# A change to a kernel

A Trainium2 kernel in Tile. Each change is traced through the code before it is run; then its result is given, and at the end why.

## The inputs

From the reference program:

~~~python
kernel_name = 'mk_xattn_seq_d4_seqx_r8_47b00c'
~~~

The reference program's inputs, by name, type and shape:

~~~text
x: float32 [16, 56, 256]
ctx_1024: float32 [16, 1500, 128]
pos_1xS: int32 [1, 56]
mask_BxS2_bk0: bool [16, 1500]
mask_BxS_ik0: int32 [16, 56]
L0_xattn_W_mem: float32 [256, 128]
L0_xattn_W_gate: float32 [256, 512]
L0_xattn_b_gate: float32 [256]
L0_xattn_norm_w: float32 [256]
L1_xattn_ln_q_g: float32 [256]
L1_xattn_ln_q_b: float32 [256]
L1_xattn_Wq: float32 [256, 1024]
L1_xattn_Wkv: float32 [128, 2048]
L1_xattn_Wo: float32 [1024, 256]
L1_xattn_attn_gate: float32 [1]
L1_xattn_ln_ff_g: float32 [256]
L1_xattn_ln_ff_b: float32 [256]
L1_xattn_W1: float32 [256, 1024]
L1_xattn_W2: float32 [1024, 256]
L1_xattn_ff_gate: float32 [1]
L2_xattn_ln_in_w: float32 [256]
L2_xattn_ln_post_attn_w: float32 [256]
L2_xattn_ln_post_cross_w: float32 [256]
L2_xattn_v_qkv: float32 [256, 768]
L2_xattn_l_qkv: float32 [256, 768]
L2_xattn_v_dense: float32 [256, 256]
L2_xattn_l_dense: float32 [256, 256]
L2_xattn_cq_w: float32 [256, 128]
L2_xattn_ckv_w: float32 [128, 256]
L2_xattn_cdense_w: float32 [128, 256]
L2_xattn_v_gate: float32 [256, 688]
L2_xattn_v_up: float32 [256, 688]
L2_xattn_v_down: float32 [688, 256]
L2_xattn_l_gate: float32 [256, 688]
L2_xattn_l_up: float32 [256, 688]
L2_xattn_l_down: float32 [688, 256]
L3_xattn_ln_q_g: float32 [256]
L3_xattn_ln_q_b: float32 [256]
L3_xattn_Wq: float32 [256, 1024]
L3_xattn_Wkv: float32 [128, 2048]
L3_xattn_Wo: float32 [1024, 256]
L3_xattn_attn_gate: float32 [1]
L3_xattn_ln_ff_g: float32 [256]
L3_xattn_ln_ff_b: float32 [256]
L3_xattn_W1: float32 [256, 1024]
L3_xattn_W2: float32 [1024, 256]
L3_xattn_ff_gate: float32 [1]
~~~

## The kernel

This version passes the check below.

~~~python
from contextlib import ExitStack
from functools import partial
import concourse.bass as bass
import concourse.tile as tile
from concourse import mybir
from concourse.masks import make_identity
from concourse._compat import with_exitstack
F32 = mybir.dt.float32
BF16 = mybir.dt.bfloat16
I32 = mybir.dt.int32
U32 = mybir.dt.uint32
U8 = mybir.dt.uint8
AF = mybir.ActivationFunctionType
ALU = mybir.AluOpType
AX = mybir.AxisListType
PSUM = bass.MemoryType.PSUM
B, N, M = 16, 56, 1500
D, DM = 256, 128
G = 4
NG = B // G
T = G * N
NT = G // 2
TP = 2 * N
NC, CP = 12, 125
H = 16
R = H * N
UW = 4 * N
FFI = 1024
I2 = 688
NF2 = 6
BIG = 1.0e30
VEC = {
    n: 2 * i
    for i, n in enumerate(
        [
            "L1_ln_q_g", "L1_ln_q_b", "L1_ln_ff_g", "L1_ln_ff_b",
            "L2_ln_in_w", "L2_ln_post_cross_w", "L2_ln_post_attn_w",
            "L3_ln_q_g", "L3_ln_q_b", "L3_ln_ff_g", "L3_ln_ff_b",
        ]
    )
}
GATE = {"L1_attn": 0, "L1_ff": 1, "L3_attn": 2, "L3_ff": 3}
@with_exitstack
def tile_kernel(ctx: ExitStack, tc: tile.TileContext, a, layers=4, groups=NG):
    nc = tc.nc
    const = ctx.enter_context(tc.tile_pool(name="const", bufs=1))
    wpool = ctx.enter_context(tc.tile_pool(name="w", bufs=4))
    kpool = ctx.enter_context(tc.tile_pool(name="ctxp", bufs=2))
    big = ctx.enter_context(tc.tile_pool(name="big", bufs=2))
    ppool = ctx.enter_context(tc.tile_pool(name="pp", bufs=3))
    spool = ctx.enter_context(tc.tile_pool(name="sums", bufs=2))
    xpool = ctx.enter_context(tc.tile_pool(name="xp", bufs=2))
    small = ctx.enter_context(tc.tile_pool(name="small", bufs=12))
    ps_s = ctx.enter_context(tc.tile_pool(name="ps_s", bufs=3, space=PSUM))
    ps_t = ctx.enter_context(tc.tile_pool(name="ps_t", bufs=1, space=PSUM))
    ps_o = ctx.enter_context(tc.tile_pool(name="ps_o", bufs=2, space=PSUM))
    ps_m = ctx.enter_context(tc.tile_pool(name="ps_m", bufs=2, space=PSUM))
    def psum(pool, tag):
        return pool.tile([128, 512], F32, tag=tag, name=tag)
    def mm():
        return psum(ps_m, "mm")
    def stat(w):
        return small.tile([128, w], F32, tag="stat", name="stat", padded_shape=[128, 16])
    def load_kt(b):
        kt = kpool.tile([DM, M], F32, tag="kt", name="kt")
        nc.sync.dma_start(kt, a["ctxT"][b])
        return kt
    def load_kv(b):
        kv = kpool.tile([CP, NC, DM], F32, tag="kv", name="kv")
        nc.sync.dma_start(kv, a["ctx"][b])
        return kv
    def room(name):
        return ppool.tile([128, NC * UW], F32, tag="x", name=name)
    def load_w(*parts, tag="w", bufs=None):
        w = wpool.tile([128, 2048], F32, tag=tag, bufs=bufs, name=tag)
        got, at = [], 0
        for src, c, f in parts:
            view = w[:, at : at + c * f].rearrange("p (c f) -> p c f", c=c)
            rows = src.shape[0]
            full = rows // 128
            nc.sync.dma_start(
                view[:, :full, :], src[: full * 128, :].rearrange("(c p) f -> p c f", p=128)
            )
            if rows % 128:
                nc.sync.dma_start(view[: rows % 128, full, :], src[full * 128 :, :])
            got.append(view)
            at += c * f
        return got
    xs = []
    for gi in range(groups):
        x = const.tile([TP, NT, D], F32, name=f"x{gi}")
        nc.sync.dma_start(x, a["x"][gi * T : (gi + 1) * T, :].rearrange("(i p) d -> p i d", p=TP))
        xs.append(x)
    ident = const.tile([128, 128], F32, name="ident")
    make_identity(nc, ident)
    hm = const.tile([128, 24], F32, name="hm")
    nc.sync.dma_start(hm, a["head_masks"])
    m_self, m_cross = hm[:, 0:8], hm[:, 8:24]
    causal = const.tile([TP, N], F32, name="causal")
    nc.sync.dma_start(causal, a["causal"])
    vecs = const.tile([128, 22], F32, name="vecs")
    nc.sync.dma_start(vecs, a["vecs"])
    gates = const.tile([128, 4], F32, name="gates")
    nc.sync.dma_start(gates, a["gates"].to_broadcast([128, 4]))
    nc.scalar.activation(gates, gates, AF.Tanh)
    nw_b = const.tile([TP, D], F32, name="nw_b")
    nc.sync.dma_start(nw_b, a["norm_w"].to_broadcast([TP, D]))
    bg_b = const.tile([TP, D], F32, name="bg_b")
    nc.sync.dma_start(bg_b, a["b_gate"].to_broadcast([TP, D]))
    eps5 = const.tile([128, 1], F32, name="eps5")
    nc.vector.memset(eps5, 1e-5)
    eps6 = const.tile([128, 1], F32, name="eps6")
    nc.vector.memset(eps6, 1e-6)
    mask8 = const.tile([CP, B, NC], U8, name="mask8")
    nc.sync.dma_start(mask8, a["mask_k"])
    mcol = const.tile([CP, B, NC], F32, name="mcol")
    nc.vector.tensor_scalar(mcol, mask8, BIG, -BIG, ALU.mult, ALU.add)
    ones = const.tile([CP, 128], F32, name="ones")
    nc.vector.memset(ones, 1.0)
    vm = const.tile([128, B, N], BF16, name="vm")
    nvm = const.tile([128, B, N], BF16, name="nvm")
    tt = room("tt").bitcast(I32)
    nc.sync.dma_start(tt[:, : B * N], a["token_types"].to_broadcast([128, B * N]))
    is1 = room("is1")
    nc.vector.tensor_scalar(is1[:, : B * N], tt[:, : B * N], 1.0, None, ALU.is_equal)
    is1v = is1[:, : B * N].rearrange("p (b n) -> p b n", b=B)
    nc.vector.memset(vm, 0.0)
    nc.vector.tensor_mul(vm[:, :, : N - 1], is1v[:, :, : N - 1], is1v[:, :, 1:])
    nc.vector.tensor_scalar(nvm, vm, -1.0, 1.0, ALU.mult, ALU.add)
    rope = const.tile([TP, 32], F32, name="rope")
    tab = const.tile([N, 33], F32, name="tab")
    nc.sync.dma_start(tab, a["rope_table"])
    posi = const.tile([N, N], I32, name="posi")
    nc.sync.dma_start(posi, a["positions"].to_broadcast([N, N]))
    posf = const.tile([N, N], F32, name="posf")
    nc.vector.tensor_copy(posf, posi)
    wrap = const.tile([N, N], F32, name="wrap")
    nc.vector.tensor_scalar(wrap, posf, 0.0, float(N), ALU.is_lt, ALU.mult)
    nc.vector.tensor_add(posf, posf, wrap)
    nc.vector.tensor_scalar(posf, posf, 0.0, float(N - 1), ALU.max, ALU.min)
    pick = const.tile([N, 2, N], F32, name="pick")
    for i in range(2):
        nc.vector.tensor_scalar(pick[:, i, :], posf, tab[:, 32:33], None, ALU.is_equal)
    rp = mm()
    nc.tensor.matmul(
        rp[:TP, :32], pick.rearrange("p i n -> p (i n)"), tab[:, 0:32], start=True, stop=True
    )
    nc.vector.tensor_copy(rope, rp[:TP, :32])
    def scalar_copy(out, in_, scale=1.0):
        nc.scalar.activation(out, in_, AF.Copy, scale=scale)
    def to_T(xn):
        p = mm()
        for c in range(2):
            for i in range(NT):
                nc.tensor.transpose(
                    p[:, c * T + i * TP : c * T + (i + 1) * TP],
                    xn[:, i, c * 128 : (c + 1) * 128],
                    ident[:TP, :TP],
                )
        return p[:, : 2 * T].rearrange("p (c t) -> p c t", c=2)
    def layernorm_T(x, g, b):
        st = stat(NT * 6)[:TP]
        mv = stat(NT * 2)[:TP]
        for i in range(NT):
            nc.vector.bn_stats(st[:, i * 6 : i * 6 + 6], x[:, i, :])
            nc.vector.bn_aggr(mv[:, i * 2 : i * 2 + 2], st[:, i * 6 : i * 6 + 6])
        rstd = stat(NT)[:TP]
        nc.scalar.activation(
            rstd, mv.rearrange("p (i s) -> p i s", s=2)[:, :, 1], AF.Sqrt, bias=eps5[:TP]
        )
        nc.vector.reciprocal(rstd, rstd)
        xn = xpool.tile([TP, NT, D], F32, tag="xn", name="xn")
        for i in range(NT):
            nc.vector.tensor_scalar(
                xn[:, i, :], x[:, i, :], mv[:, 2 * i : 2 * i + 1], rstd[:, i : i + 1],
                ALU.subtract, ALU.mult,
            )
        p = to_T(xn)
        xT = xpool.tile([128, 2, T], F32, tag="xT", bufs=5, name="xT")
        gc, bc = VEC[g], VEC[b]
        for c in range(2):
            nc.vector.tensor_scalar(
                xT[:, c, :], p[:, c, :], vecs[:, gc + c : gc + c + 1],
                vecs[:, bc + c : bc + c + 1], ALU.mult, ALU.add,
            )
        return xT
    def rms_rstd(x):
        ss = stat(NT)[:TP]
        sq = xpool.tile([TP, NT, D], F32, tag="xn", name="sq")
        for i in range(NT):
            nc.scalar.activation(sq[:, i, :], x[:, i, :], AF.Square, accum_out=ss[:, i : i + 1])
        rstd = stat(NT)[:TP]
        nc.scalar.activation(rstd, ss, AF.Sqrt, bias=eps6[:TP], scale=1.0 / D)
        nc.vector.reciprocal(rstd, rstd)
        return rstd
    def rmsnorm_T(x, w, gi, masked):
        rstd = rms_rstd(x)
        xn = xpool.tile([TP, NT, D], F32, tag="xn", name="xn")
        for i in range(NT):
            nc.vector.tensor_scalar(
                xn[:, i, :], x[:, i, :], rstd[:, i : i + 1], None, ALU.mult
            )
        p = to_T(xn)
        wc = VEC[w]
        if not masked:
            xT = xpool.tile([128, 2, T], F32, tag="xT", bufs=5, name="xT")
            for c in range(2):
                nc.vector.tensor_scalar(
                    xT[:, c, :], p[:, c, :], vecs[:, wc + c : wc + c + 1], None, ALU.mult
                )
            return xT
        out = []
        for m in (vm, nvm):
            xT = xpool.tile([128, 2, T], F32, tag="xT", bufs=5, name="xT")
            mrow = m[:, gi * G : (gi + 1) * G, :].rearrange("p b n -> p (b n)")
            for c in range(2):
                nc.vector.scalar_tensor_tensor(
                    xT[:, c, :], p[:, c, :], vecs[:, wc + c : wc + c + 1], mrow,
                    ALU.mult, ALU.mult,
                )
            out.append(xT)
        return out
    def attend(segs, kvs, out):
        w = UW // len(segs)
        x = room("x")[:CP].rearrange("p (c r) -> p c r", c=NC)
        step = 2 if w == UW else 6
        for i, (q, kt, mask) in enumerate(segs):
            for c0 in range(0, NC, step):
                sc = psum(ps_s, "sc")
                for j in range(step):
                    c = c0 + j
                    nc.tensor.matmul(
                        sc[:CP, j * w : (j + 1) * w], kt[:, c * CP : (c + 1) * CP], q,
                        start=True, stop=True,
                    )
                src = sc[:CP, : step * w].rearrange("p (c r) -> p c r", c=step)
                dst = x[:, c0 : c0 + step, i * w : (i + 1) * w]
                on_dve = (c0 // step) % 3 == 1
                if mask is None:
                    if on_dve:
                        nc.vector.tensor_copy(dst, src)
                    else:
                        scalar_copy(dst, src)
                    continue
                for j in range(step):
                    m = mask[:, c0 + j : c0 + j + 1]
                    if on_dve:
                        nc.vector.tensor_scalar(dst[:, j], src[:, j], m, None, ALU.add)
                    else:
                        nc.scalar.activation(dst[:, j], src[:, j], AF.Identity, bias=m)
        top = spool.tile([CP, 2, UW], F32, tag="top", name="top")
        nc.vector.tensor_tensor(top, x[:, 0:2], x[:, 2:4], ALU.max)
        for c in range(4, NC, 2):
            nc.vector.tensor_tensor(top, top, x[:, c : c + 2], ALU.max)
        nc.vector.tensor_tensor(top[:, 0], top[:, 0], top[:, 1], ALU.max)
        t = psum(ps_t, "t")
        for j in range(2):
            nc.tensor.transpose(
                t[:TP, j * CP : (j + 1) * CP], top[:, 0, j * TP : (j + 1) * TP], ident[:CP, :CP]
            )
        nm = stat(2)[:TP]
        nc.vector.tensor_reduce(
            nm, t[:TP, : 2 * CP].rearrange("p (j k) -> p j k", j=2), AX.X, ALU.max, negate=True
        )
        for j in range(2):
            nc.tensor.transpose(
                t[:CP, 256 + j * TP : 256 + (j + 1) * TP],
                nm[:, j : j + 1].to_broadcast([TP, CP]), ident[:TP, :TP],
            )
        low = spool.tile([CP, UW], F32, tag="low", name="low")
        scalar_copy(low, t[:CP, 256 : 256 + UW])
        for c in range(0, NC, 3):
            part = x[:, c : c + 3]
            nc.gpsimd.tensor_tensor(
                part, part, low.unsqueeze(1).to_broadcast([CP, 3, UW]), ALU.add
            )
            nc.scalar.activation(part, part, AF.Exp)
        total = spool.tile([CP, 2, UW], F32, tag="total", name="total")
        nc.gpsimd.tensor_tensor(total, x[:, 0:2], x[:, 2:4], ALU.add)
        for c in range(4, NC, 2):
            nc.gpsimd.tensor_tensor(total, total, x[:, c : c + 2], ALU.add)
        nc.gpsimd.tensor_tensor(total[:, 0], total[:, 0], total[:, 1], ALU.add)
        o = psum(ps_o, "o")
        last = None
        for i, kv in enumerate(kvs):
            for c in range(NC):
                av = nc.tensor.matmul(
                    o[:, i * w : (i + 1) * w], kv[:, c, :], x[:, c, i * w : (i + 1) * w],
                    start=(c == 0), stop=(c == NC - 1), skip_group_check=True,
                )
                if c == 0:
                    in_order(av, last)
            last = av
        den = nc.tensor.matmul(
            o[:, 256 : 256 + UW], ones, total[:, 0], start=True, stop=True, skip_group_check=True
        )
        in_order(den, last)
        rd = spool.tile([128, UW], F32, tag="rd", name="rd")
        nc.vector.reciprocal(rd, o[:, 256 : 256 + UW])
        nc.vector.tensor_tensor(out, o[:, :UW], rd, ALU.mult)
    def in_order(later, earlier):
        if earlier is not None:
            tc.add_manual_dep(
                later.ins, earlier.ins.name,
                mybir.DependencyInfo(mybir.DependencyClass.NoSync, mybir.DependencyReason.DATA),
                reason="groups of sums in a bank",
            )
    def units(qa, kt, kv, mask, ot):
        for u in range(0, R, UW):
            attend([(qa[:, u : u + UW], kt, mask)], [kv], ot[:, u : u + UW])
    def long_tile(name):
        return big.tile([128, 1920], F32, tag="qT", name=name)
    def pre0(gi):
        x = xs[gi]
        w_mem, w_memT, w_gateT = load_w(
            (a["L0_W_mem"], 2, DM), (a["L0_W_memT"], 1, D), (a["L0_W_gateT"], 4, D)
        )
        w_memT = w_memT[:, 0, :]
        p = to_T(x)
        l0 = long_tile("l0")
        hT = l0[:, : 2 * T].rearrange("p (c t) -> p c t", c=2)
        nc.vector.tensor_copy(hT, p)
        q = mm()
        for c in range(2):
            nc.tensor.matmul(q[:, :T], w_mem[:, c, :], hT[:, c, :], start=(c == 0), stop=(c == 1))
        qT = l0[:, 2 * T : 3 * T]
        scalar_copy(qT, q[:, :T], 1.0 / 16.0)
        return hT, qT, l0[:, 3 * T : 4 * T], w_memT, w_gateT
    def att0(gi, state):
        hT, qT, cT, w_memT, w_gateT = state
        segs = [
            (qT[:, b * N : (b + 1) * N], load_kt(gi * G + b), None) for b in range(G)
        ]
        attend(segs, [load_kv(gi * G + b) for b in range(G)], cT)
    def post0(gi, state):
        x = xs[gi]
        hT, qT, cT, w_memT, w_gateT = state
        mp = mm()
        for c in range(2):
            nc.tensor.matmul(
                mp[:, c * T : (c + 1) * T], w_memT[:, c * 128 : (c + 1) * 128], cT,
                start=True, stop=True,
            )
        mT = xpool.tile([128, 2, T], F32, tag="xT", bufs=5, name="mT")
        scalar_copy(mT, mp[:, : 2 * T].rearrange("p (c t) -> p c t", c=2))
        gp = mm()
        for i in range(NT):
            for f in range(4):
                src = hT if f < 2 else mT
                nc.tensor.matmul(
                    gp[:TP, i * D : (i + 1) * D], src[:, f % 2, i * TP : (i + 1) * TP],
                    w_gateT[:, f, :], start=(f == 0), stop=(f == 3),
                )
        gate = xpool.tile([TP, NT, D], F32, tag="xn", name="gate")
        for i in range(NT):
            nc.vector.tensor_add(gate[:, i, :], gp[:TP, i * D : (i + 1) * D], bg_b)
        nc.scalar.activation(gate, gate, AF.Sigmoid)
        np_ = mm()
        for i in range(NT):
            nc.tensor.matmul(
                np_[:TP, i * D : (i + 1) * D], cT[:, i * TP : (i + 1) * TP], w_memT,
                start=True, stop=True,
            )
        nc.vector.tensor_mul(
            gate, np_[:TP, : NT * D].rearrange("p (i d) -> p i d", i=NT), gate
        )
        nc.vector.tensor_add(x, x, gate)
        rstd = rms_rstd(x)
        for i in range(NT):
            nc.vector.scalar_tensor_tensor(
                x[:, i, :], x[:, i, :], rstd[:, i : i + 1], nw_b, ALU.mult, ALU.mult
            )
    heads_w = {}
    def pre13(name, gi):
        x = xs[gi]
        if name not in heads_w:
            heads_w[name] = load_w(
                (a[name + "_WkT"], 8, DM), (a[name + "_Wv"], 1, H * 64), tag="wl", bufs=1
            )
        (wq,) = load_w((a[name + "_Wq"], 2, H * 64))
        xT = layernorm_T(x, name + "_ln_q_g", name + "_ln_q_b")
        qT = long_tile("qT")[:, : 8 * T].rearrange("p (j t) -> p j t", j=8)
        for j0 in range(0, 8, 2):
            p = mm()
            for j in range(2):
                for c in range(2):
                    nc.tensor.matmul(
                        p[:, j * T : (j + 1) * T],
                        wq[:, c, (j0 + j) * 128 : (j0 + j + 1) * 128], xT[:, c, :],
                        start=(c == 0), stop=(c == 1),
                    )
            scalar_copy(
                qT[:, j0 : j0 + 2, :], p[:, : 2 * T].rearrange("p (j t) -> p j t", j=2), 0.125
            )
        return [qT, absorbed(name, qT, 0)]
    def absorbed(name, qT, pr):
        wkT = heads_w[name][0]
        tok = slice(pr * TP, (pr + 1) * TP)
        qa = big.tile([128, 2, H, N], F32, tag="qa", name="qa")
        for e in range(2):
            for j0 in range(0, 8, 4):
                p = mm()
                for j in range(4):
                    nc.tensor.matmul(
                        p[:, j * TP : (j + 1) * TP],
                        wkT[e * 64 : (e + 1) * 64, j0 + j, :],
                        qT[e * 64 : (e + 1) * 64, j0 + j, tok],
                        start=True, stop=True,
                    )
                for b in range(2):
                    src = p[:, : 4 * TP].rearrange("p (j b n) -> p b j n", b=2, n=N)[:, b]
                    dst = qa[:, b].rearrange("p (j e) n -> p e j n", e=2)[:, e, j0 : j0 + 4]
                    if b:
                        nc.vector.tensor_copy(dst, src)
                    else:
                        scalar_copy(dst, src)
        return qa
    def att13(name, gi, state):
        qT, qa = state
        wv = heads_w[name][1][:, 0, :]
        oT = big.tile([128, 8, T], F32, tag="hT", bufs=3, name="oT")
        for pr in range(NT):
            tok = slice(pr * TP, (pr + 1) * TP)
            after = absorbed(name, qT, pr + 1) if pr + 1 < NT else None
            ot = big.tile([128, 2, H, N], F32, tag="ot", name="ot")
            for b in range(2):
                bi = gi * G + pr * 2 + b
                units(
                    qa[:, b].rearrange("p h n -> p (h n)"), load_kt(bi), load_kv(bi), mcol[:, bi],
                    ot[:, b].rearrange("p h n -> p (h n)"),
                )
            for j0 in range(0, 8, 4):
                p = mm()
                for j in range(4):
                    for e in range(2):
                        h = 2 * (j0 + j) + e
                        nc.tensor.matmul(
                            p[e * 64 : (e + 1) * 64, j * TP : (j + 1) * TP],
                            wv[:, h * 64 : (h + 1) * 64], ot[:, :, h, :],
                            start=True, stop=True,
                        )
                scalar_copy(
                    oT[:, j0 : j0 + 4, tok], p[:, : 4 * TP].rearrange("p (j t) -> p j t", j=4)
                )
            qa = after
        state.append(oT)
    def post13(name, gi, state):
        x = xs[gi]
        oT = state[2]
        gc = GATE[name + "_attn"]
        (wo,) = load_w((a[name + "_Wo"], 8, D))
        p = mm()
        for i in range(NT):
            for j in range(8):
                nc.tensor.matmul(
                    p[:TP, i * D : (i + 1) * D], oT[:, j, i * TP : (i + 1) * TP], wo[:, j, :],
                    start=(j == 0), stop=(j == 7),
                )
        xf = x.rearrange("p i d -> p (i d)")
        nc.vector.scalar_tensor_tensor(
            xf, p[:TP, : NT * D], gates[:TP, gc : gc + 1], xf, ALU.mult, ALU.add
        )
        (w1,) = load_w((a[name + "_W1"], 2, FFI))
        xT = layernorm_T(x, name + "_ln_ff_g", name + "_ln_ff_b")
        hT = big.tile([128, 8, T], F32, tag="hT", bufs=3, name="hT")
        for j0 in range(0, 8, 2):
            p = mm()
            for j in range(2):
                for c in range(2):
                    nc.tensor.matmul(
                        p[:, j * T : (j + 1) * T],
                        w1[:, c, (j0 + j) * 128 : (j0 + j + 1) * 128], xT[:, c, :],
                        start=(c == 0), stop=(c == 1),
                    )
            nc.scalar.activation(
                hT[:, j0 : j0 + 2, :], p[:, : 2 * T].rearrange("p (j t) -> p j t", j=2), AF.Gelu
            )
        (w2,) = load_w((a[name + "_W2"], 8, D))
        p = mm()
        for i in range(NT):
            for j in range(8):
                nc.tensor.matmul(
                    p[:TP, i * D : (i + 1) * D], hT[:, j, i * TP : (i + 1) * TP], w2[:, j, :],
                    start=(j == 0), stop=(j == 7),
                )
        nc.vector.scalar_tensor_tensor(
            xf, p[:TP, : NT * D], gates[:TP, gc + 1 : gc + 2], xf, ALU.mult, ALU.add
        )
    def self_attention(qT, kT, vb, b, cT):
        tok = slice(b * N, (b + 1) * N)
        sp = psum(ps_s, "sc")
        tmp = room("tmp")
        qblk = tmp[:, :R].rearrange("p (c h n) -> p c h n", c=2, h=8)
        for c in range(2):
            nc.vector.tensor_tensor(
                qblk[:, c], qT[:, c, tok].unsqueeze(1).to_broadcast([128, 8, N]),
                m_self.unsqueeze(2).to_broadcast([128, 8, N]), ALU.mult,
            )
            for j in range(4):
                at = (c * 4 + j) * N
                nc.tensor.matmul(
                    sp[:TP, at : at + N],
                    qblk[:, c, 2 * j : 2 * j + 2, :].rearrange("p h n -> p (h n)"),
                    kT[:, c, tok], start=True, stop=True,
                )
        s = tmp[:TP, R : R + 8 * N].rearrange("p (j k) -> p j k", j=8)
        nc.vector.tensor_tensor(
            s, sp[:TP, : 8 * N].rearrange("p (j k) -> p j k", j=8),
            causal.unsqueeze(1).to_broadcast([TP, 8, N]), ALU.add,
        )
        mx = stat(8)[:TP]
        nc.vector.tensor_reduce(mx, s, AX.X, ALU.max)
        nc.vector.tensor_tensor(s, s, mx.unsqueeze(2).to_broadcast([TP, 8, N]), ALU.subtract)
        nc.scalar.activation(s, s, AF.Exp)
        den = stat(8)[:TP]
        nc.vector.tensor_reduce(den, s, AX.X, ALU.add)
        nc.vector.reciprocal(den, den)
        nc.vector.tensor_tensor(s, s, den.unsqueeze(2).to_broadcast([TP, 8, N]), ALU.mult)
        pt = tmp[:N, R + 8 * N : 2 * R + 8 * N].rearrange("p (c r) -> p c r", c=2)
        for c in range(2):
            t = psum(ps_s, "sc")
            for j in range(4):
                nc.tensor.transpose(
                    t[:N, j * TP : (j + 1) * TP], s[:, c * 4 + j, :], ident[:TP, :TP]
                )
            scalar_copy(pt[:, c, :], t[:N, : 4 * TP])
            o = mm()
            nc.tensor.matmul(
                o[:, : 8 * N], vb[:, c * 128 : (c + 1) * 128], pt[:, c, :], start=True, stop=True
            )
            own_heads(o[:, : 8 * N], m_self, 8, tmp[:, 2 * R + 8 * N :], cT[:, c, tok])
    def own_heads(o, m, nh, own, out):
        own = own.rearrange("p (h n) -> p h n", h=nh)
        nc.vector.tensor_tensor(
            own, o.rearrange("p (h n) -> p h n", h=nh),
            m.unsqueeze(2).to_broadcast([128, nh, N]), ALU.mult,
        )
        nc.vector.tensor_reduce(out, own.rearrange("p h n -> p n h"), AX.X, ALU.add)
    def pre2(gi):
        x = xs[gi]
        xf = x.rearrange("p i d -> p (i d)")
        (wqv,) = load_w((a["L2_v_qkv"], 2, 3 * D))
        (wql,) = load_w((a["L2_l_qkv"], 2, 3 * D))
        vd, ld, cqw, ckT, cv, cd = load_w(
            (a["L2_v_dense"], 2, D), (a["L2_l_dense"], 2, D), (a["L2_cq_w"], 2, DM),
            (a["L2_ckT"], 1, DM), (a["L2_cv"], 1, DM), (a["L2_cdense_w"], 1, D),
        )
        xe = rmsnorm_T(x, "L2_ln_in_w", gi, True)
        experts = [(xe[0], wqv, 0), (xe[0], wqv, 1), (xe[1], wql, 0), (xe[1], wql, 1)]
        l2 = long_tile("l2")
        qkT = l2[:, : 4 * T].rearrange("p (c t) -> p c t", c=4)
        for i in range(NT):
            p = mm()
            for n, (xT, w, c) in enumerate(experts):
                nc.tensor.matmul(
                    p[:TP, :512], xT[:, c, i * TP : (i + 1) * TP], w[:, c, 0:512],
                    start=(n == 0), stop=(n == 3),
                )
            pv = p[:TP, :512].rearrange("p (h d) -> p h d", d=16)
            qk = room("qk")[:TP, :1024].rearrange("p (s h d) -> p s h d", s=2, d=16)
            def tabl(lo, hi):
                return rope[:, lo:hi].unsqueeze(1).to_broadcast([TP, 32, hi - lo])
            nc.vector.tensor_tensor(qk[:, 0], pv, tabl(0, 16), ALU.mult)
            nc.vector.tensor_tensor(qk[:, 1, :, 0:8], pv[:, :, 8:16], tabl(16, 24), ALU.mult)
            nc.vector.tensor_tensor(qk[:, 1, :, 8:16], pv[:, :, 0:8], tabl(24, 32), ALU.mult)
            nc.vector.tensor_add(qk[:, 0], qk[:, 0], qk[:, 1])
            flat = qk[:, 0].rearrange("p h d -> p (h d)")
            t = psum(ps_s, "sc")
            for c in range(4):
                nc.tensor.transpose(
                    t[:, c * TP : (c + 1) * TP], flat[:, c * 128 : (c + 1) * 128], ident[:TP, :TP]
                )
            tv = t[:, : 4 * TP].rearrange("p (c n) -> p c n", c=4)
            scalar_copy(qkT[:, 0:2, i * TP : (i + 1) * TP], tv[:, 0:2, :], 0.25)
            nc.vector.tensor_copy(qkT[:, 2:4, i * TP : (i + 1) * TP], tv[:, 2:4, :])
        v = l2[:N, 4 * T : 4 * T + G * D].rearrange("p (b d) -> p b d", b=G)
        for b0 in range(0, G, 2):
            p = mm()
            for b in range(2):
                tok = slice((b0 + b) * N, (b0 + b + 1) * N)
                for n, (xT, w, c) in enumerate(experts):
                    nc.tensor.matmul(
                        p[:N, b * D : (b + 1) * D], xT[:, c, tok], w[:, c, 512:768],
                        start=(n == 0), stop=(n == 3),
                    )
            scalar_copy(v[:, b0 : b0 + 2, :], p[:N, : 2 * D].rearrange("p (b d) -> p b d", b=2))
        cT = xpool.tile([128, 2, T], F32, tag="xT", bufs=5, name="cT")
        for b in range(G):
            self_attention(qkT[:, 0:2, :], qkT[:, 2:4, :], v[:, b, :], b, cT)
        ce = long_tile("ce")[:, : 4 * T].rearrange("p (n c t) -> p n c t", n=2, c=2)
        for n, m in enumerate((vm, nvm)):
            mrow = m[:, gi * G : (gi + 1) * G, :].rearrange("p b n -> p (b n)")
            nc.vector.tensor_tensor(
                ce[:, n], cT, mrow.unsqueeze(1).to_broadcast([128, 2, T]), ALU.mult
            )
        p = mm()
        for i in range(NT):
            for n in range(2):
                for c in range(2):
                    nc.tensor.matmul(
                        p[:TP, i * D : (i + 1) * D], ce[:, n, c, i * TP : (i + 1) * TP],
                        (vd, ld)[n][:, c, :], start=(n + c == 0), stop=(n + c == 2),
                    )
        nc.vector.tensor_add(xf, xf, p[:TP, : NT * D])
        xT = rmsnorm_T(x, "L2_ln_post_cross_w", gi, False)
        p = mm()
        for c in range(2):
            nc.tensor.matmul(p[:, :T], cqw[:, c, :], xT[:, c, :], start=(c == 0), stop=(c == 1))
        cq = xpool.tile([128, 2, T], F32, tag="cq", bufs=2, name="cq")
        scalar_copy(cq[:, 0, :], p[:, :T], 8.0 ** -0.5)
        return cq, ckT, cv, cd
    def att2(gi, state):
        x = xs[gi]
        xf = x.rearrange("p i d -> p (i d)")
        cq, ckT, cv, cd = state
        ccT = cq[:, 1, :]
        for b in range(G):
            tok = slice(b * N, (b + 1) * N)
            qblk = room("cqblk")[:, :R]
            nc.vector.tensor_tensor(
                qblk.rearrange("p (h n) -> p h n", h=H),
                cq[:, 0, tok].unsqueeze(1).to_broadcast([128, H, N]),
                m_cross.unsqueeze(2).to_broadcast([128, H, N]), ALU.mult,
            )
            qo = big.tile([128, 2, R], F32, tag="qa", name="qo")
            for hf in range(2):
                half = slice(hf * (R // 2), (hf + 1) * (R // 2))
                p = mm()
                nc.tensor.matmul(p[:, : R // 2], ckT[:, 0, :], qblk[:, half], start=True, stop=True)
                scalar_copy(qo[:, 0, half], p[:, : R // 2])
            bi = gi * G + b
            units(qo[:, 0, :], load_kt(bi), load_kv(bi), None, qo[:, 1, :])
            own = room("cown")[:, :R].rearrange("p (h n) -> p h n", h=H)
            for hf in range(2):
                p = mm()
                nc.tensor.matmul(
                    p[:, : R // 2], cv[:, 0, :], qo[:, 1, hf * (R // 2) : (hf + 1) * (R // 2)],
                    start=True, stop=True,
                )
                nc.vector.tensor_tensor(
                    own[:, hf * 8 : (hf + 1) * 8, :],
                    p[:, : R // 2].rearrange("p (h n) -> p h n", h=8),
                    m_cross[:, hf * 8 : (hf + 1) * 8].unsqueeze(2).to_broadcast([128, 8, N]),
                    ALU.mult,
                )
            nc.vector.tensor_reduce(ccT[:, tok], own.rearrange("p h n -> p n h"), AX.X, ALU.add)
        p = mm()
        for i in range(NT):
            nc.tensor.matmul(
                p[:TP, i * D : (i + 1) * D], ccT[:, i * TP : (i + 1) * TP], cd[:, 0, :],
                start=True, stop=True,
            )
        nc.vector.tensor_add(xf, xf, p[:TP, : NT * D])
    def post2(gi, state):
        x = xs[gi]
        xf = x.rearrange("p i d -> p (i d)")
        xe = rmsnorm_T(x, "L2_ln_post_attn_w", gi, True)
        hs, downs = [], []
        for n, e in enumerate("vl"):
            (wg,) = load_w((a[f"L2_{e}_gate"], 2, I2))
            (wu,) = load_w((a[f"L2_{e}_up"], 2, I2))
            hT = big.tile([128, 8, T], F32, tag="hT", bufs=3, name="h2T")
            for f in range(NF2):
                cols = slice(f * 128, min(I2, (f + 1) * 128))
                w = cols.stop - cols.start
                p = mm()
                for k, wt in enumerate((wg, wu)):
                    for c in range(2):
                        nc.tensor.matmul(
                            p[:w, k * T : (k + 1) * T], wt[:, c, cols], xe[n][:, c, :],
                            start=(c == 0), stop=(c == 1),
                        )
                nc.scalar.activation(hT[:w, f, :], p[:w, :T], AF.Silu)
                nc.vector.tensor_tensor(hT[:w, f, :], p[:w, T : 2 * T], hT[:w, f, :], ALU.mult)
            hs.append(hT)
            downs.append(load_w((a[f"L2_{e}_down"], NF2, D))[0])
        p = mm()
        for i in range(NT):
            for n in range(2):
                for f in range(NF2):
                    w = min(128, I2 - f * 128)
                    nc.tensor.matmul(
                        p[:TP, i * D : (i + 1) * D], hs[n][:w, f, i * TP : (i + 1) * TP],
                        downs[n][:w, f, :],
                        start=(n + f == 0), stop=(n == 1 and f == NF2 - 1),
                    )
        nc.vector.tensor_add(xf, xf, p[:TP, : NT * D])
    parts = [(pre0, att0, post0)]
    for name in ("L1", "L3"):
        parts.append(tuple(partial(f, name) for f in (pre13, att13, post13)))
    parts.insert(2, (pre2, att2, post2))
    items = [(*parts[l], gi) for l in range(layers) for gi in range(groups)]
    states = {0: items[0][0](items[0][3])}
    for k in range(len(items) + 1):
        if k:
            _, _, post, gi = items[k - 1]
            post(gi, states.pop(k - 1))
            if k > len(items) - groups:
                nc.sync.dma_start(
                    a["out"][gi * T : (gi + 1) * T, :].rearrange("(i p) d -> p i d", p=TP), xs[gi]
                )
        if k + 1 < len(items):
            states[k + 1] = items[k + 1][0](items[k + 1][3])
        if k < len(items):
            _, att, _, gi = items[k]
            att(gi, states[k])
def constants():
    import numpy as np
    p = np.arange(128)
    head_masks = np.concatenate(
        [p[:, None] // 16 == np.arange(8), p[:, None] // 8 == np.arange(16)], axis=1
    ).astype(np.float32)
    t = np.arange(N)
    causal = np.where(t[:, None] >= t[None, :], 0.0, -BIG).astype(np.float32)
    inv = np.float32(1.0) / np.float32(10000.0) ** (np.arange(0, 16, 2, dtype=np.float32) / np.float32(16))
    freqs = np.outer(t.astype(np.float32), inv).astype(np.float32)
    c, s = np.cos(freqs), np.sin(freqs)
    table = np.concatenate([c, c, -s, s, t[:, None]], axis=1).astype(np.float32)
    return {"head_masks": head_masks, "causal": np.concatenate([causal, causal]), "rope_table": table}
def layout(i):
    import numpy as np
    i = {k: np.asarray(v) for k, v in i.items()}
    c = i["ctx_1024"]
    out = {
        "x": i["x"].reshape(B * N, D),
        "ctx": c.reshape(B, NC, CP, DM).transpose(0, 2, 1, 3),
        "ctxT": c.transpose(0, 2, 1),
        "mask_k": np.ascontiguousarray(i["mask_BxS2_bk0"]).view(np.uint8).reshape(B, NC, CP).transpose(2, 0, 1),
        "token_types": i["mask_BxS_ik0"].reshape(1, B * N),
        "positions": i["pos_1xS"],
        "norm_w": i["L0_xattn_norm_w"].reshape(1, D),
        "b_gate": i["L0_xattn_b_gate"].reshape(1, D),
        "L0_W_mem": i["L0_xattn_W_mem"],
        "L0_W_memT": i["L0_xattn_W_mem"].T,
        "L0_W_gateT": i["L0_xattn_W_gate"].T,
        "vecs": np.concatenate(
            [i[n[:2] + "_xattn" + n[2:]].reshape(2, 128) for n in VEC]
        ).T,
        "gates": np.concatenate(
            [i[n[:2] + "_xattn" + n[2:] + "_gate"] for n in GATE]
        ).reshape(1, 4),
        "L2_ckT": i["L2_xattn_ckv_w"][:, :128].T,
        "L2_cv": i["L2_xattn_ckv_w"][:, 128:],
    }
    for l in ("L1", "L3"):
        for w in ("Wq", "Wo", "W1", "W2"):
            out[f"{l}_{w}"] = i[f"{l}_xattn_{w}"]
        out[f"{l}_WkT"] = i[f"{l}_xattn_Wkv"][:, : H * 64].T
        out[f"{l}_Wv"] = i[f"{l}_xattn_Wkv"][:, H * 64 :]
    for w in (
        "v_qkv", "l_qkv", "v_dense", "l_dense", "cq_w", "cdense_w",
        "v_gate", "v_up", "v_down", "l_gate", "l_up", "l_down",
    ):
        out[f"L2_{w}"] = i[f"L2_xattn_{w}"]
    out.update(constants())
    return {k: np.ascontiguousarray(v) for k, v in out.items()}
def kernel(**inputs):
    import concourse.bacc as _bacc
    import concourse.tile as _tile
    from concourse.bass_utils import run_bass_kernel_spmd as _run
    nc = _bacc.Bacc("TRN2", target_bir_lowering=False, num_devices=1)
    arrays, args = {}, {}
    for name, v in layout(inputs).items():
        arrays[f"in_{name}"] = v
        args[name] = nc.dram_tensor(
            f"in_{name}", v.shape, mybir.dt.from_np(v.dtype), kind="ExternalInput"
        ).ap()
    args["out"] = nc.dram_tensor("out_x", (B * N, D), F32, kind="ExternalOutput").ap()
    with _tile.TileContext(nc) as tc:
        tile_kernel(tc, args)
    r = _run(nc, [arrays], core_ids=[0])
    return r.results[0]["out_x"].reshape(B, N, D)
~~~

## The check

Each version is built for the chip and then run in the instruction-level simulator with its race detector on. The run must end, and the outputs must be finite and agree with the reference within bounds. A version can fail by a data race, a semaphore race, a deadlock, NaN or inf, wrong values, a read of memory that it has not written, or a refusal by the build. The simulator fills memory that was never written with NaN and refuses most reads of bytes that still belong to an earlier tile. Tile gives a tile its slot at its first write; tiles of one tag take their slots in the order in which the code first writes them, while other ready work may be reordered; a deadlock over slots is found when the kernel is built.

## Change 1, to the kernel above

~~~diff
--- before.py
+++ after.py
@@ -220,11 +220,20 @@
                 )
             out.append(xT)
         return out
+    put_off = []
+    def settle():
+        while put_off:
+            put_off.pop(0)()
     def attend(segs, kvs, out):
+        x, total, w = weights(segs)
+        settle()
+        put_off.append(partial(weighted_sums, x, total, w, kvs, out))
+    def weights(segs):
         w = UW // len(segs)
         x = room("x")[:CP].rearrange("p (c r) -> p c r", c=NC)
         step = 2 if w == UW else 6
         for i, (q, kt, mask) in enumerate(segs):
+            kt = kt()
             for c0 in range(0, NC, step):
                 sc = psum(ps_s, "sc")
                 for j in range(step):
@@ -280,9 +289,12 @@
         for c in range(4, NC, 2):
             nc.gpsimd.tensor_tensor(total, total, x[:, c : c + 2], ALU.add)
         nc.gpsimd.tensor_tensor(total[:, 0], total[:, 0], total[:, 1], ALU.add)
+        return x, total, w
+    def weighted_sums(x, total, w, kvs, out):
         o = psum(ps_o, "o")
         last = None
         for i, kv in enumerate(kvs):
+            kv = kv()
             for c in range(NC):
                 av = nc.tensor.matmul(
                     o[:, i * w : (i + 1) * w], kv[:, c, :], x[:, c, i * w : (i + 1) * w],
@@ -307,7 +319,9 @@
             )
     def units(qa, kt, kv, mask, ot):
         for u in range(0, R, UW):
-            attend([(qa[:, u : u + UW], kt, mask)], [kv], ot[:, u : u + UW])
+            attend([(qa[:, u : u + UW], lambda: kt, mask)], [lambda: kv], ot[:, u : u + UW])
+    def afterwards(f):
+        put_off.append(f)
     def long_tile(name):
         return big.tile([128, 1920], F32, tag="qT", name=name)
     def pre0(gi):
@@ -329,9 +343,10 @@
     def att0(gi, state):
         hT, qT, cT, w_memT, w_gateT = state
         segs = [
-            (qT[:, b * N : (b + 1) * N], load_kt(gi * G + b), None) for b in range(G)
+            (qT[:, b * N : (b + 1) * N], partial(load_kt, gi * G + b), None) for b in range(G)
         ]
-        attend(segs, [load_kv(gi * G + b) for b in range(G)], cT)
+        attend(segs, [partial(load_kv, gi * G + b) for b in range(G)], cT)
+        settle()
     def post0(gi, state):
         x = xs[gi]
         hT, qT, cT, w_memT, w_gateT = state
@@ -429,21 +444,22 @@
                     qa[:, b].rearrange("p h n -> p (h n)"), load_kt(bi), load_kv(bi), mcol[:, bi],
                     ot[:, b].rearrange("p h n -> p (h n)"),
                 )
-            for j0 in range(0, 8, 4):
-                p = mm()
-                for j in range(4):
-                    for e in range(2):
-                        h = 2 * (j0 + j) + e
-                        nc.tensor.matmul(
-                            p[e * 64 : (e + 1) * 64, j * TP : (j + 1) * TP],
-                            wv[:, h * 64 : (h + 1) * 64], ot[:, :, h, :],
-                            start=True, stop=True,
-                        )
-                scalar_copy(
-                    oT[:, j0 : j0 + 4, tok], p[:, : 4 * TP].rearrange("p (j t) -> p j t", j=4)
-                )
+            afterwards(partial(values, wv, ot, oT[:, :, tok]))
             qa = after
+        settle()
         state.append(oT)
+    def values(wv, ot, oT):
+        for j0 in range(0, 8, 4):
+            p = mm()
+            for j in range(4):
+                for e in range(2):
+                    h = 2 * (j0 + j) + e
+                    nc.tensor.matmul(
+                        p[e * 64 : (e + 1) * 64, j * TP : (j + 1) * TP],
+                        wv[:, h * 64 : (h + 1) * 64], ot[:, :, h, :],
+                        start=True, stop=True,
+                    )
+            scalar_copy(oT[:, j0 : j0 + 4], p[:, : 4 * TP].rearrange("p (j t) -> p j t", j=4))
     def post13(name, gi, state):
         x = xs[gi]
         oT = state[2]
@@ -609,6 +625,21 @@
         cq = xpool.tile([128, 2, T], F32, tag="cq", bufs=2, name="cq")
         scalar_copy(cq[:, 0, :], p[:, :T], 8.0 ** -0.5)
         return cq, ckT, cv, cd
+    def own_values(cv, sums, out):
+        own = room("cown")[:, :R].rearrange("p (h n) -> p h n", h=H)
+        for hf in range(2):
+            p = mm()
+            nc.tensor.matmul(
+                p[:, : R // 2], cv, sums[:, hf * (R // 2) : (hf + 1) * (R // 2)],
+                start=True, stop=True,
+            )
+            nc.vector.tensor_tensor(
+                own[:, hf * 8 : (hf + 1) * 8, :],
+                p[:, : R // 2].rearrange("p (h n) -> p h n", h=8),
+                m_cross[:, hf * 8 : (hf + 1) * 8].unsqueeze(2).to_broadcast([128, 8, N]),
+                ALU.mult,
+            )
+        nc.vector.tensor_reduce(out, own.rearrange("p h n -> p n h"), AX.X, ALU.add)
     def att2(gi, state):
         x = xs[gi]
         xf = x.rearrange("p i d -> p (i d)")
@@ -630,20 +661,8 @@
                 scalar_copy(qo[:, 0, half], p[:, : R // 2])
             bi = gi * G + b
             units(qo[:, 0, :], load_kt(bi), load_kv(bi), None, qo[:, 1, :])
-            own = room("cown")[:, :R].rearrange("p (h n) -> p h n", h=H)
-            for hf in range(2):
-                p = mm()
-                nc.tensor.matmul(
-                    p[:, : R // 2], cv[:, 0, :], qo[:, 1, hf * (R // 2) : (hf + 1) * (R // 2)],
-                    start=True, stop=True,
-                )
-                nc.vector.tensor_tensor(
-                    own[:, hf * 8 : (hf + 1) * 8, :],
-                    p[:, : R // 2].rearrange("p (h n) -> p h n", h=8),
-                    m_cross[:, hf * 8 : (hf + 1) * 8].unsqueeze(2).to_broadcast([128, 8, N]),
-                    ALU.mult,
-                )
-            nc.vector.tensor_reduce(ccT[:, tok], own.rearrange("p h n -> p n h"), AX.X, ALU.add)
+            afterwards(partial(own_values, cv[:, 0, :], qo[:, 1, :], ccT[:, tok]))
+        settle()
         p = mm()
         for i in range(NT):
             nc.tensor.matmul(
~~~

### Trace

1. The hunks, in order.
- `put_off`, `settle`, `attend`: the tail of each attention unit becomes a queued closure, run at the next `settle()`. It touches tag "x" (3 slots), the "sums" tiles (2 slots each) and `ps_o` (2 banks).
- `weights`: `kt = kt()`, so the `kt` load is called per segment.
- `weighted_sums`: `kv = kv()` per segment; it writes `o`, `rd` and `out`.
- `units`: wraps `kt` and `kv` in lambdas. `afterwards` appends to the queue.
- `att0`: partials for the loads, with `settle()` at the end.
- `att13`: the value projection moves into `values`, queued per `pr`. It touches "mm" (2 banks), `ot` (2 slots) and `oT`.
- `att2`: the head selection moves into `own_values`, queued per `b`. It touches "mm", tag "x" (`cown`), `qo` (tag "qa", 2 slots) and `ccT`.

2. Closures. Could `lambda: kt` see a later value? `kt` and `kv` are parameters of `units`, fixed for that call. `partial` binds `x, total, w, kvs, out` at once. The names `values` and `own_values` are defined before the driver loop runs. Closed.

3. `att0`. `weights` calls `load_kt` four times against two `kt` slots. The scores of segment 0 are written in code before the third load, so slot 0 is released by work already present. `kv` behaves the same way inside `weighted_sums`. The queue is empty at the first `settle()`, and the last one drains it. `w` = 224/4 = 56 and `cT` is 224 wide, as before. Closed.

4. Units within one `att13` or `att2` batch. Unit u writes `x_u` and `total_u`; unit u+1 writes `x_{u+1}` and `total_{u+1}`; then `weighted_sums` of u runs. Two `total` and two `x` tiles are live against 2 and 3 slots. `total_{u+2}` needs `total_u` released; its only late reader is the `den` matmul, emitted before unit u+2. That matmul needs `o`, freed by `rd` and the final multiply. No ring. `kv` of batch b is last read after the first `weights` of batch b+1, when two `kv` tiles are live in two slots; the third load comes later. Closed.

5. `att13`, shapes. `oT[:, :, tok]` is [128, 8, 112]; `oT[:, j0 : j0 + 4]` of it is [128, 4, 112], the same region as the old `oT[:, j0 : j0 + 4, tok]`. `settle()` precedes `state.append(oT)`. The data is right.

6. `att13`, tag "qa". The driver calls `pre13(k+1)` before `att13(k)`, so `qa0(k)` and `qa0(k+1)` fill both slots. Then `absorbed(name, qT, 1)` asks for a third. Its first `p = mm()` tiles are filled and their copies wait for `qa0(k)` to be released. Does that release need "mm"? The readers of `qa0(k)` are the score matmuls of pr = 0, which write `sc` in `ps_s`. Their tails use `ps_t` and `ps_o`. None of those needs "mm". `values` for pr = 0 reads `ot`, not `qa`, so its delay holds no `qa` slot. `ot` of pr = 1 has its own second slot. The scores finish, `qa0(k)` frees, the copies proceed. Closed.

7. `att2` with both "qa" slots free, as at k = 8 (L2, group 0). The prologue is `pre2(k+1)`, which takes no "qa" tile. `qo(0)` takes one slot and `qo(1)` the other. Order for b = 1: `cqblk`, two "mm" tiles copied into `qo(1)`, `weights` of unit 0, then `settle()` runs the last sums of b = 0 and `own_values(0)`. For b = 2, `qo(2)` needs `qo(0)` released; `own_values(0)` is already ahead of it. Tag "x" around the boundary in first-write order: `x(0,u3)`, `cqblk(1)`, `x(1,u0)`, `cown(0)`. `cown(0)` needs a fourth place; `cqblk(1)` is freed when its two matmuls are done, and `x(0,u3)` by its sums. Closed for these items.

8. Does any item of `att2` run with a "qa" slot taken by something else? Items are L0: k 0-3, L1: 4-7, L2: 8-11, L3: 12-15. At k = 11 the driver runs `states[k + 1] = items[k + 1][0](...)`, which is `pre13("L3", 0)`, and then `att2(3, ...)`. `pre13` ends with `absorbed(name, qT, 0)`, which writes a "qa" tile, `qa0(L3)`. Its readers are the scores in `att13` at k = 12. Could those run early and free it? Their result goes to `room("x")`, tag "x", whose tiles are first written in code order, after every "x" tile of `att2` at k = 11. So they cannot finish while `att2` is stopped, and `qa0(L3)` keeps its slot. `att2(3)` has one "qa" slot.

9. `att2(3)` with one slot, traced.
- b = 0: `qo(0)` takes the slot left by `qo(3)` of k = 10. That one is free, since `settle()` ended that item. The four units run. Still queued: the last `weighted_sums` and `own_values(0)`, which reads `qo(0)[:, 1]`.
- b = 1: hf = 0 writes "mm" tile P1 by `nc.tensor.matmul(p[:, : R // 2], ckT[:, 0, :], qblk[:, half], ...)`. The copy `scalar_copy(qo[:, 0, half], p[:, : R // 2])` is the first write of `qo(1)` and needs a "qa" slot. hf = 1 writes P2, whose copy goes to the same `qo(1)`.
- "mm" has bufs=2, so P1 and P2 occupy both slots until their copies run.
- The slot for `qo(1)` comes only from the release of `qo(0)`, whose remaining readers are the two matmuls in `own_values(0)`.
- The first of those writes P3 = `mm()`, later in code than P1 and P2, so it waits for P1 to be released.

10. Can reordering open this ring? The last `weighted_sums` of b = 0 depends on neither `qo(1)` nor "mm", so it may run. P3 may not be first written before P1 and P2, since one tag is taken in code order. P1 is released only by the copy into `qo(1)`. The ring is P3 → P1 → `qo(1)` → `qo(0)` → P3. A second bar stands too: `cown(0)` follows `x(1,u0)` in tag "x", and `x(1,u0)` needs scores from `qo(1)`. In the old code `own_values` work preceded `qo(1)` and P1, so one slot sufficed there.

11. Remaining: `final settle()` in `att2` precedes the read of `ccT` by the `cd` matmuls, so those values are complete. Operands are unchanged in engine and memory; GpSimd still touches only SBUF. No new pool or tag adds space.

12. Weighing. The arithmetic and the data order are intact. The slot ring at k = 11, b = 1 depends on no timing and is found when the kernel is built, before any value exists. The forecast is a deadlock over slots between tags "qa" and "mm".

Verdict before the run: it deadlocks (chance of passing: 5 in 100).

### Result

The version deadlocked.

~~~text
DeadlockException: Deadlock detected!
Tile w_13831 (needed by I-13832, InstDMACopy from kernel.py::81) is waiting for a slot of tag 'w' (without tag= or offset=, a tile's tag is its name) of pool 'w' (bufs=4); all of that tag's slots are held by w_10738, w_13781, w_13783, w_13828.
Tile kt_13427 (needed by I-13428, InstDMACopy from kernel.py::66) is waiting for a slot of tag 'kt' (without tag= or offset=, a tile's tag is its name) of pool 'ctxp' (bufs=2); all of that tag's slots are held by kt_12801, kt_13114.
Tile qo_12794 (needed by I-12797, InstActivation from kernel.py::150) is waiting for a slot of tag 'qa' of pool 'big' (bufs=2); all of that tag's slots are held by qa_12475, qo_12506.
Tile mm_12879 (needed by I-12880, InstMatmult from kernel.py::632) is waiting for a slot of tag 'mm' (without tag= or offset=, a tile's tag is its name) of pool 'ps_m' (bufs=2); all of that tag's slots are held by mm_12795, mm_12798.
Tile kv_13429 (needed by I-13430, InstDMACopy from kernel.py::70) is waiting for a slot of tag 'kv' (without tag= or offset=, a tile's tag is its name) of pool 'ctxp' (bufs=2); all of that tag's slots are held by kv_12803, kv_13116.
If the tiles on a line above must be live at the same time, raise bufs= for their tag or give some of them another tag.
  line 788, in kernel: with _tile.TileContext(nc) as tc:
~~~

## Trying a fix

Steps 8 to 10 found it: qo_12794, wanted by I-12797, finds "qa" held by qa_12475 and qo_12506; mm_12879 waits behind mm_12795 and mm_12798. The repair can give `qo` two slots; "ot", same size and idle during `att2`, has them.

~~~diff
--- before.py
+++ after.py
@@ -654,5 +654,5 @@
                 m_cross.unsqueeze(2).to_broadcast([128, H, N]), ALU.mult,
             )
-            qo = big.tile([128, 2, R], F32, tag="qa", name="qo")
+            qo = big.tile([128, 2, R], F32, tag="ot", name="qo")
             for hf in range(2):
                 half = slice(hf * (R // 2), (hf + 1) * (R // 2))
~~~

`qo(1)` now takes the second "ot" slot, so both "mm" copies run and `own_values(0)` frees `qo(0)` before `qo(2)`. Both tiles hold 1792 floats per partition, so no space is added. The new risk is the handover with `att13` at k = 7 to 8 and 11 to 12, but each side ends with `settle()`, so earlier readers precede in code. A second ring over tag "x" is the remaining doubt. Chance of passing: 90 in 100.

The patched version passed the check.

The run confirms that the slot ring is gone and no second one over tag "x" stops the build; the patched version was not run on a chip. A second slot for `qo` is one repair and not the only one: by the same ordering, a `settle()` ahead of the next `qo` and its "mm" tiles would also open the ring, but it would give up the delay at that boundary. The patch cures the fault and keeps every delayed tail of the change. It gives up some freedom at the handovers: the first `qo` tiles at k = 8 wait for the "ot" tiles of L1, and L3's first "ot" tiles wait for the last `qo` tiles.

## Why change 1 failed

The deciding rule, from the check's text, is that tiles of one tag are first written in code order: a delayed reader that needs a tile of a tag stands behind every earlier tile of it.

In the passing kernel the `cv` matmuls stood before the next `qo` and its "mm" tiles, so one free "qa" slot was enough.

On a chip. The build stops while the instructions are being ordered, so no program exists and nothing reaches a chip.

The trace in hindsight. The forecast was right. Steps 8 to 10 decided it and hold. In the message `qa_12475` is `qa0(L3)` of step 8, and `qo_12506` and `qo_12794` are `qo(0)` and `qo(1)` of step 9. The lines on "w", "kt" and "kv" follow from the ring: `kt_12801` and `kv_12803`, for example, belong to b = 1, whose scores wait for `qo(1)`. The second bar in step 10, `cown(0)` behind `x(1,u0)` in tag "x", is not named by the message. It holds back `cown(0)` but not the two matmuls that free `qo(0)`, so it is not what closed the ring. In the patched version that code order remains, but it closes no ring, because `qo(1)` no longer waits for `own_values(0)`.

To carry over. When a change delays the last reader of a tile past the next iteration's allocations, list for every tag that reader needs which tiles now come before it, and count the slots with the neighbouring item's prefetched tiles included, here at the L2 to L3 boundary.
